# A change to a kernel

A Trainium2 kernel in Tile. Each change is traced through the code before it is run; then its result is given, and at the end why.

## The reference

~~~python
import numpy as np
import jax
import jax.numpy as jnp
def _softmax(x, axis=-1):
    return jax.nn.softmax(x, axis=axis)
def _gelu(x):
    return jax.nn.gelu(x, approximate=True)
def _silu(x):
    return jax.nn.silu(x)
def _sigmoid(x):
    return jax.nn.sigmoid(x)
def _layernorm(x, axis=-1, eps=1e-05):
    m = jnp.mean(x, axis=axis, keepdims=True)
    v = jnp.var(x, axis=axis, keepdims=True)
    return (x - m) / jnp.sqrt(v + eps)
def _scatter_add(tgt, idx, src, axis=0):
    return tgt.at[idx].add(src)
def _segment_sum(src, seg, n):
    return jax.ops.segment_sum(src, seg, n)
kernel_name = 'mk_seq_postln_d1_jaxref_r4_b56138'
def setup_inputs(seed: int=0):
    np.random.seed(seed)
    _w = jnp.asarray
    def _L0_attn_setup():
        import jax, jax.numpy as jnp
        import numpy as np
        import math
        D_MODEL = 512
        NUM_HEADS = 16
        HEAD_DIM = D_MODEL // NUM_HEADS
        key = jax.random.key(seed)
        k_x, k_wqkv, k_bqkv, k_wo, k_bo = jax.random.split(key, 5)
        B, S = (2, 512)
        scale = 1.0 / math.sqrt(D_MODEL)
        return {'x': jax.random.normal(k_x, (B, S, D_MODEL), dtype=jnp.float32), 'w_qkv': jax.random.normal(k_wqkv, (3 * D_MODEL, D_MODEL), dtype=jnp.float32) * scale, 'b_qkv': jax.random.normal(k_bqkv, (3 * D_MODEL,), dtype=jnp.float32) * 0.01, 'w_out': jax.random.normal(k_wo, (D_MODEL, D_MODEL), dtype=jnp.float32) * scale, 'b_out': jax.random.normal(k_bo, (D_MODEL,), dtype=jnp.float32) * 0.01}
    _L0_attn_in = _L0_attn_setup()
    def _L0_ffn_setup():
        import jax, jax.numpy as jnp
        import numpy as np
        ZERO_POINT = 128.0
        def _dequant(wq, scale):
            return (wq.astype(jnp.float32) - ZERO_POINT) * scale[:, None]
        key = jax.random.key(seed)
        ks = jax.random.split(key, 7)
        H, I = (512, 2048)
        B, S = (2, 512)
        hidden_state = jax.random.normal(ks[0], (B, S, H), dtype=jnp.float32)
        gate_w = jax.random.randint(ks[1], (I, H), 0, 64, dtype=jnp.int32)
        up_w = jax.random.randint(ks[2], (I, H), 0, 64, dtype=jnp.int32)
        down_w = jax.random.randint(ks[3], (H, I), 0, 64, dtype=jnp.int32)
        gate_scale = jax.random.uniform(ks[4], (I,), dtype=jnp.float32) * 0.02
        up_scale = jax.random.uniform(ks[5], (I,), dtype=jnp.float32) * 0.02
        down_scale = jax.random.uniform(ks[6], (H,), dtype=jnp.float32) * 0.02
        return {'hidden_state': hidden_state, 'gate_w': gate_w, 'gate_scale': gate_scale, 'up_w': up_w, 'up_scale': up_scale, 'down_w': down_w, 'down_scale': down_scale}
    _L0_ffn_in = _L0_ffn_setup()
    _d = {'L0_attn_x': _L0_attn_in['x'], 'L0_attn_w_qkv': _L0_attn_in['w_qkv'], 'L0_attn_b_qkv': _L0_attn_in['b_qkv'], 'L0_attn_w_out': _L0_attn_in['w_out'], 'L0_attn_b_out': _L0_attn_in['b_out'], 'L0_ffn_gate_w': _L0_ffn_in['gate_w'], 'L0_ffn_gate_scale': _L0_ffn_in['gate_scale'], 'L0_ffn_up_w': _L0_ffn_in['up_w'], 'L0_ffn_up_scale': _L0_ffn_in['up_scale'], 'L0_ffn_down_w': _L0_ffn_in['down_w'], 'L0_ffn_down_scale': _L0_ffn_in['down_scale']}
    _x0 = _d['L0_attn_x']
    _d['L0_attn_x'] = jax.random.normal(jax.random.fold_in(jax.random.key(seed), 1), (4, 512, 512), dtype=_x0.dtype)
    del _x0
    return _d
def reference(L0_attn_x, L0_attn_w_qkv, L0_attn_b_qkv, L0_attn_w_out, L0_attn_b_out, L0_ffn_gate_w, L0_ffn_gate_scale, L0_ffn_up_w, L0_ffn_up_scale, L0_ffn_down_w, L0_ffn_down_scale):
    def _L0_attn_ref(x, w_qkv, b_qkv, w_out, b_out):
        import jax, jax.numpy as jnp
        import numpy as np
        import math
        D_MODEL = 512
        NUM_HEADS = 16
        HEAD_DIM = D_MODEL // NUM_HEADS
        B, S, D = x.shape
        H, Hd = (NUM_HEADS, HEAD_DIM)
        qkv = jnp.einsum('bsd,ed->bse', x, w_qkv) + b_qkv
        qkv = qkv.reshape(B, S, 3, H, Hd)
        q = jnp.transpose(qkv[:, :, 0], (0, 2, 1, 3))
        k = jnp.transpose(qkv[:, :, 1], (0, 2, 1, 3))
        v = jnp.transpose(qkv[:, :, 2], (0, 2, 1, 3))
        scores = jnp.einsum('bhqd,bhkd->bhqk', q, k) / math.sqrt(Hd)
        causal = jnp.triu(jnp.full((S, S), -jnp.inf, dtype=scores.dtype), k=1)
        scores = scores + causal[None, None]
        attn = jax.nn.softmax(scores, axis=-1)
        out = jnp.einsum('bhqk,bhkd->bhqd', attn, v)
        out = jnp.transpose(out, (0, 2, 1, 3)).reshape(B, S, D)
        return jnp.einsum('bsd,ed->bse', out, w_out) + b_out
    def _L0_ffn_ref(hidden_state, gate_w, gate_scale, up_w, up_scale, down_w, down_scale):
        import jax, jax.numpy as jnp
        import numpy as np
        ZERO_POINT = 128.0
        def _dequant(wq, scale):
            return (wq.astype(jnp.float32) - ZERO_POINT) * scale[:, None]
        Wg = _dequant(gate_w, gate_scale)
        Wu = _dequant(up_w, up_scale)
        Wd = _dequant(down_w, down_scale)
        g = jnp.einsum('bsh,ih->bsi', hidden_state, Wg)
        u = jnp.einsum('bsh,ih->bsi', hidden_state, Wu)
        h = jax.nn.silu(g) * u
        return jnp.einsum('bsi,hi->bsh', h, Wd)
    x = L0_attn_x
    x = _layernorm(x + _L0_attn_ref(x, L0_attn_w_qkv, L0_attn_b_qkv, L0_attn_w_out, L0_attn_b_out), axis=-1)
    x = _layernorm(x + _L0_ffn_ref(x, L0_ffn_gate_w, L0_ffn_gate_scale, L0_ffn_up_w, L0_ffn_up_scale, L0_ffn_down_w, L0_ffn_down_scale), axis=-1)
    return x
_drawn_inputs = setup_inputs
def setup_inputs(seed=0):
    import zlib
    import numpy as np
    out = dict(_drawn_inputs(seed))
    spreads = {}
    factors = {}
    for name, (base, spread) in spreads.items():
        noise = np.random.default_rng([zlib.crc32(name.encode()), seed]).standard_normal(out[name].shape)
        drawn = base * np.exp(spread * noise) if base else spread * noise
        out[name] = jnp.asarray(drawn.astype(out[name].dtype))
    for name, factor in factors.items():
        out[name] = (out[name] * factor).astype(out[name].dtype)
    return out
~~~

## The kernel

This version passes the check below. Lines that stand in the diff are not repeated here, as marked.

~~~python
import math
from contextlib import ExitStack
import concourse.bass as bass
import concourse.tile as tile
from concourse import mybir
from concourse.bass import ts
from concourse.masks import make_identity
from concourse._compat import with_exitstack
F32 = mybir.dt.float32
F32R = mybir.dt.float32r
I32 = mybir.dt.int32
AF = mybir.ActivationFunctionType
ALU = mybir.AluOpType
AX = mybir.AxisListType
PSUM = bass.MemoryType.PSUM
EPS = 1e-5
# ... lines 17 to 29 stand in the diff
    b_out: bass.AP,
    gate_wT: bass.AP,
    gate_s: bass.AP,
    up_wT: bass.AP,
    up_s: bass.AP,
    down_wT: bass.AP,
    down_s: bass.AP,
    out: bass.AP,
):
    nc = tc.nc
    P = 128
    B, D, S = xT.shape
    FF = gate_wT.shape[1]
    HD = 32
    NDC = D // P
# ... lines 45 to 121 stand in the diff
            out=sel[96:100], in_=sel[96:100], compare_op=ALU.not_equal, fill=1.0, base=-r,
            pattern=[[-1, 2], [0, S]], channel_multiplier=1,
# ... lines 124 to 454 stand in the diff
    from concourse.bass_utils import run_bass_kernel_spmd
    a = {k: np.asarray(v) for k, v in inputs.items()}
# ... lines 457 to 469 stand in the diff
        "gate_s": a["L0_ffn_gate_scale"].reshape(FF // 128, 128).T,
        "up_wT": a["L0_ffn_up_w"].T,
        "up_s": a["L0_ffn_up_scale"].reshape(FF // 128, 128).T,
        "down_wT": a["L0_ffn_down_w"].T,
        "down_s": a["L0_ffn_down_scale"].reshape(1, D),
    }
    nc = bacc.Bacc("TRN2", target_bir_lowering=False, num_devices=1)
    arrays, args = {}, []
    for name, v in laid.items():
        v = np.ascontiguousarray(v)
        arrays[f"in_{name}_dram"] = v
        args.append(
            nc.dram_tensor(
                f"in_{name}_dram", v.shape, mybir.dt.from_np(v.dtype), kind="ExternalInput"
# ... lines 484 to 490 stand in the diff
~~~

## The check

Each version is built for the chip and then run in the instruction-level simulator with its race detector on. The run must end, and the outputs must be finite and agree with the reference within bounds. A version can fail by a data race, a semaphore race, a deadlock, NaN or inf, wrong values, a read of memory that it has not written, or a refusal by the build. The simulator fills memory that was never written with NaN and refuses most reads of bytes that still belong to an earlier tile. Tile gives a tile its slot at its first write; tiles of one tag take their slots in the order in which the code first writes them, while other ready work may be reordered; a deadlock over slots is found when the kernel is built. The race detector takes semaphore waits and drains, with what follows from them, as order. Queue order serves between TensorE's matmuls and transposes, except in the row-tile case below; on another engine it does not order a compute instruction's write after an earlier compute instruction's read, whatever the distance. It also counts as data races, when nothing orders them, two engines on one PSUM bank and 32-partition quadrant, reads included; two matmuls from different row tiles of one tiling mode into one bank and quadrant; and two Pool instructions in which different Q7 cores both read or both write the same 16 partitions, the cores being counted from each operand's start partition. A wait on an engine's compute instruction covers its earlier compute instructions. Most reads of SBUF or PSUM bytes last written under another tensor's name are refused, padding included.

## Change 1, to the kernel above

~~~diff
--- before.py
+++ after.py
@@ -17,13 +17,25 @@
 ZERO_POINT = 128.0
 MASKED = -3.0e38
 HI, LO = 0, 1
+NBA, NBF = 5, 3
+NKT = 2
+TLS = True
+NU = 71
+GROUP = 4
+PREFETCH = 6
+BACKLOG = 12.0
+CENG = "d"
+SLOT = "Q T0 | V S0 S1 a3 | e T1 | S2 | T2 A0 | S3 A1 | T3 M | A2"
+PHI = ("act", "act", "act", "act")
+PLO = ("pool", "pool", "pool", "pool")
 @with_exitstack
 def tile_attention_ffn_postln(
     ctx: ExitStack,
     tc: tile.TileContext,
     x: bass.AP,
     xT: bass.AP,
-    w_qkvT: bass.AP,
+    w_qkT: bass.AP,
+    w_vT: bass.AP,
     b_qk: bass.AP,
     b_v: bass.AP,
     w_outT: bass.AP,
@@ -45,77 +57,117 @@
     NFC = FF // P
     NT = S // P
     NP = D // (2 * HD)
+    NPAIR = B * NP
     QSCALE = 1.0 / math.sqrt(HD)
+    HALF = P // 2
+    DR = bass.MemoryType.DRAM
     const = ctx.enter_context(tc.tile_pool(name="const", bufs=1))
     small = ctx.enter_context(tc.tile_pool(name="small", bufs=4))
-    ps2 = ctx.enter_context(tc.tile_pool(name="ps2", bufs=2, space=PSUM))
-    ps1 = ctx.enter_context(tc.tile_pool(name="ps1", bufs=4, space=PSUM))
-    dram = ctx.enter_context(tc.tile_pool(name="dram", bufs=1, space=bass.MemoryType.DRAM))
-    def bank(name):
-        return ps1.tile([P, S], F32, tag="b1", name=name)
-    def banks2(name):
-        return ps2.tile([P, 2, S], F32, tag="b2", name=name)
+    work = ctx.enter_context(tc.tile_pool(name="work", bufs=2))
+    ps = ctx.enter_context(tc.tile_pool(name="ps", bufs=1, space=PSUM))
+    dram = ctx.enter_context(tc.tile_pool(name="dram", bufs=1, space=DR))
+    def bank(name, fill=False):
+        return ps.tile([P, S], F32, tag="f" if fill else "a", name=name, bufs=NBF if fill else NBA)
+    def u(name, dt=F32R):
+        return work.tile([P, S], dt, tag="u", name=name, bufs=NU)
     ident = const.tile([P, P], F32, name="ident")
     make_identity(nc, ident)
     ident_r = const.tile([P, P], F32R, name="ident_r")
     nc.vector.tensor_copy(ident_r, ident)
-    mask = const.tile([P, 2, P], F32, name="mask")
+    mask = const.tile([P, S], F32, name="mask")
     nc.gpsimd.memset(mask, 0.0)
     nc.gpsimd.affine_select(
-        out=mask, in_=mask, compare_op=ALU.is_ge, fill=MASKED, base=0,
-        pattern=[[0, 2], [-1, P]], channel_multiplier=1,
+        out=mask[:, S - P :], in_=mask[:, S - P :], compare_op=ALU.is_ge, fill=MASKED, base=0,
+        pattern=[[-1, P]], channel_multiplier=1,
     )
-    eps = const.tile([P, NT], F32, name="eps")
+    eps = const.tile([P, 1], F32, name="eps")
     nc.gpsimd.memset(eps, EPS)
-    neghalf = const.tile([P, NT], F32, name="neghalf")
+    neghalf = const.tile([P, 1], F32, name="neghalf")
     nc.gpsimd.memset(neghalf, -0.5)
-    def wtile(pool, name, **kw):
-        return pool.tile([P, 4, D], F32R, tag="w", name=name, **kw)
-    def u4(name):
-        return const.tile([P, 2, S], F32R, tag="u4", name=name, bufs=17)
-    def stage(name, dt=F32):
-        return const.tile([P, S], dt, tag="stage", name=name, bufs=4)
-    def split(hi, lo, src, hi_eng="pool", lo_eng="pool"):
-        if hi_eng == "pool":
-            nc.gpsimd.tensor_scalar(hi, src, 1.0, 1.0, ALU.mult, ALU.mult)
-        elif hi_eng == "dve":
-            nc.vector.tensor_copy(hi, src)
-        else:
-            nc.scalar.copy(hi, src)
-        if lo_eng == "pool":
-            nc.gpsimd.tensor_tensor(lo, src, hi.bitcast(F32), ALU.subtract)
-        else:
-            nc.vector.tensor_tensor(lo, src, hi.bitcast(F32), ALU.subtract)
-    p1 = tc.tile_pool(name="p1", bufs=2)
-    w1 = p1.__enter__()
-    q_dram = dram.tile([B, NDC, 2, P, S], F32, name="q_dram")
-    k_dram = dram.tile([B, NDC, 2, P, S], F32, name="k_dram")
+    q_dram = dram.tile([B, NDC, 3 * P, S], F32, name="q_dram")
+    k_dram = dram.tile([B, NDC, 3 * P, S], F32, name="k_dram")
+    v_dram = dram.tile([B, NT * 2, P, D], F32, name="v_dram")
+    w_dram = dram.tile([3 * NFC, P, S], F32, name="w_dram")
     x1_dram = dram.tile([B * S, D], F32, name="x1_dram")
     bqk_sb = const.tile([P, 2 * NDC], F32, name="bqk_sb")
-    bv_sb = const.tile([HD, D // HD], F32, name="bv_sb")
-    bo_sb = w1.tile([P, D], F32, name="bo_sb", bufs=1)
-    wqkv = {}
-    def load_w(t, c, src, tiles):
-        s = stage(f"ws_{t}_{c}")
+    bv_sb = const.tile([P, D], F32, name="bv_sb")
+    bo_sb = const.tile([P, D], F32, name="bo_sb")
+    ds_sb = const.tile([P, D], F32, name="ds_sb")
+    gs_sb = const.tile([P, NFC], F32, name="gs_sb")
+    us_sb = const.tile([P, NFC], F32, name="us_sb")
+    gh_sb = const.tile([P, NFC], F32, name="gh_sb")
+    gu_sb = const.tile([P, NFC], F32, name="gu_sb")
+    def to_hi(eng, hi, src):
+        if eng == "pool":
+            nc.gpsimd.tensor_scalar(hi, src, 1.0, 1.0, ALU.mult, ALU.mult)
+        elif eng == "dve":
+            nc.vector.tensor_copy(hi, src)
+        else:
+            nc.scalar.copy(hi, src)
+    def to_lo(eng, lo, src, hi):
+        e = nc.gpsimd if eng == "pool" else nc.vector
+        e.tensor_tensor(lo, src, hi.bitcast(F32), ALU.subtract)
+    def split(name, src, hi_eng, lo_eng):
+        hi, lo = u(f"{name}_hi"), u(f"{name}_lo")
+        to_hi(hi_eng, hi, src)
+        to_lo(lo_eng, lo, src, hi)
+        return hi, lo
+    PAIRS = ((HI, HI), (HI, LO), (LO, HI))
+    ws, xs, done = {}, {}, set()
+    def load_w(t, c, src, engs):
+        s = u(f"ws_{t}_{c}", F32)
         nc.sync.dma_start(s, src)
-        split(tiles[HI][:, c, :], tiles[LO][:, c, :], s, "dve", "dve" if t == 0 else "pool")
-    def weights(t):
-        tiles = [wtile(const, f"wqkv{t}_{h}", bufs=6) for h in (HI, LO)]
-        wqkv[t] = tiles
-        return tiles
-    xs = {}
-    def load_x(b, c, engs=("pool", "pool")):
-        s = stage(f"xs_{b}_{c}")
+        ws[t, c] = split(f"w_{t}_{c}", s, *engs)
+    def load_x(b, c, engs):
+        s = u(f"xs_{b}_{c}", F32)
         nc.sync.dma_start(s, xT[b, ts(c, P), :])
-        t = u4(f"xT_{b}_{c}")
-        split(t[:, HI, :], t[:, LO, :], s, *engs)
-        xs[b, c] = t
-    NKT = 3
-    k_tiles = []
+        xs[b, c] = split(f"x_{b}_{c}", s, *engs)
+    def qk_unit(b, t, hg):
+        a = bank(f"qk_{b}_{t}_{hg}", True)
+        n = 0
+        for c in range(NDC):
+            for hw, hx in PAIRS:
+                nc.tensor.matmul(
+                    a, ws[t, c][hw][:, ts(hg, P)], xs[b, c][hx],
+                    start=(n == 0), stop=(n == 3 * NDC - 1),
+                )
+                n += 1
+        hi, lo = u(f"qkh_{b}_{t}_{hg}"), u(f"qkl_{b}_{t}_{hg}")
+        bias = bqk_sb[:, t * NDC + hg : t * NDC + hg + 1]
+        nc.scalar.activation(hi, a, AF.Identity, bias=bias)
+        nc.vector.scalar_tensor_tensor(lo, a, bias, hi.bitcast(F32), ALU.add, ALU.subtract)
+        done.add(("qk", b, t, hg))
+        dst = (q_dram, k_dram)[t][b, hg].rearrange("(i p) s -> p i s", p=P)
+        twice = hi.bitcast(F32).unsqueeze(1).to_broadcast([P, 2, S])
+        if t == 0:
+            nc.sync.dma_start(dst[:, 0::2, :], twice)
+            nc.sync.dma_start(dst[:, 1, :], lo.bitcast(F32))
+        else:
+            nc.sync.dma_start(dst[:, 0:2, :], twice)
+            nc.sync.dma_start(dst[:, 2, :], lo.bitcast(F32))
+    def v_unit(b, tt):
+        a = bank(f"v_{b}_{tt}", True)
+        n = 0
+        for c in range(NDC):
+            for hx, hw in PAIRS:
+                nc.tensor.matmul(
+                    a, xs[b, c][hx][:, ts(tt, P)], ws[2, c][hw],
+                    start=(n == 0), stop=(n == 3 * NDC - 1),
+                )
+                n += 1
+        v = u(f"v_{b}_{tt}", F32)
+        nc.vector.tensor_tensor(v, a, bv_sb, ALU.add)
+        for l, part in enumerate(split(f"v_{b}_{tt}", v, "act", "pool")):
+            nc.sync.dma_start(v_dram[b, 2 * tt + l], part.bitcast(F32))
+        done.add(("v", b, tt))
+    k_tiles, v_tiles = [], []
     for i in range(NKT):
-        kt = w1.tile([P, 2, S], F32R, name=f"kstack{i}", bufs=1)
-        k_tiles.append(kt)
-    sel = w1.tile([P, 2, S], F32, tag="p", name="sel")
+        k_tiles.append(const.tile([P, 2, S], F32R, name=f"kstack{i}"))
+    for i in range(2):
+        vt = const.tile([P, 2, 2 * NT, HALF], F32R, name=f"vpair{i}")
+        nc.gpsimd.memset(vt.bitcast(F32), 0.0)
+        v_tiles.append(vt)
+    sel = work.tile([P, 2, S], F32, tag="p", name="sel")
     nc.gpsimd.memset(sel[96:100], 0.0)
     for r in (0, 2):
         nc.gpsimd.affine_select(
@@ -124,331 +176,362 @@
         )
     for kt in k_tiles:
         nc.gpsimd.tensor_scalar(kt[96:100], sel[96:100], 1.0, 1.0, ALU.mult, ALU.mult)
-    MM_US = 0.216
-    def qk_unit(b, t, hg):
-        ps = bank(f"qk_{b}_{t}_{hg}")
-        n = 0
-        for c in range(NDC):
-            for hw, hx in ((HI, HI), (HI, LO), (LO, HI)):
-                nc.tensor.matmul(
-                    ps, wqkv[t][hw][:, c, ts(hg, P)], xs[b, c][:, hx, :],
-                    start=(n == 0), stop=(n == 3 * NDC - 1),
-                )
-                n += 1
-        st = u4(f"qks_{b}_{t}_{hg}")
-        bias = bqk_sb[:, t * NDC + hg : t * NDC + hg + 1]
-        nc.scalar.activation(st[:, HI, :], ps, AF.Identity, bias=bias)
-        nc.vector.scalar_tensor_tensor(
-            st[:, LO, :], ps, bias, st[:, HI, :].bitcast(F32), ALU.add, ALU.subtract
+    spread_f = const.tile([8, 4, HD], F32, name="spread_f")
+    nc.gpsimd.memset(spread_f, 0.0)
+    for r in (0, 4):
+        nc.gpsimd.affine_select(
+            out=spread_f, in_=spread_f, compare_op=ALU.not_equal, fill=1.0, base=-r,
+            pattern=[[-1, 4], [0, HD]], channel_multiplier=1,
         )
-        dst = (q_dram, k_dram)[t][b, hg]
-        nc.sync.dma_start(dst.rearrange("l p s -> p l s"), st.bitcast(F32))
-    vs = {}
-    def v_unit(b, tt):
-        ps = bank(f"v_{b}_{tt}")
-        n = 0
-        for c in range(NDC):
-            for hx, hw in ((HI, HI), (HI, LO), (LO, HI)):
-                nc.tensor.matmul(
-                    ps, xs[b, c][:, hx, ts(tt, P)], wqkv[2][hw][:, c, :],
-                    start=(n == 0), stop=(n == 3 * NDC - 1),
-                )
-                n += 1
-        v = u4(f"v_{b}_{tt}").rearrange("p l s -> p (l s)").rearrange(
-            "p (h l d) -> p h l d", l=2, d=HD
-        )
-        ps3 = ps.rearrange("p (h d) -> p h d", d=HD)
-        nc.scalar.copy(v[:, :, HI, :], ps3)
-        nc.vector.tensor_tensor(v[:, :, LO, :], ps3, v[:, :, HI, :].bitcast(F32), ALU.subtract)
-        vs[b, tt] = v
-    qst, kst = {}, {}
+    spread = const.tile([8, 4, HD], F32R, name="spread")
+    nc.gpsimd.tensor_scalar(spread, spread_f, 1.0, 1.0, ALU.mult, ALU.mult)
+    qst, kst, vst = {}, {}, {}
     def load_qk(t):
         b, hp = divmod(t, NP)
-        hg, r0 = hp // 2, (hp % 2) * 2 * HD
-        q = w1.tile([P, 2, S], F32R, tag="qstack", name=f"qst_{t}", bufs=2)
+        need({("qk", b, i, hp // 2) for i in (0, 1)})
+        hg, r0 = hp // 2, (hp % 2) * 2
+        q = work.tile([P, 2, S], F32R, tag="qstack", name=f"qst_{t}", bufs=NKT)
         k = k_tiles[t % NKT]
-        for dst, src, parts in ((q, q_dram, (HI, LO, HI)), (k, k_dram, (HI, HI, LO))):
-            for i, h in enumerate(parts):
-                nc.sync.dma_start(
-                    dst[i * HD : (i + 1) * HD].bitcast(F32),
-                    src[b, hg, h, r0 : r0 + 2 * HD, :].rearrange("(j d) s -> d j s", j=2),
-                )
+        for dst, src in ((q, q_dram), (k, k_dram)):
+            nc.sync.dma_start(
+                dst[0:96].bitcast(F32),
+                src[b, hg].rearrange("(r h) s -> r h s", h=4)[:, r0 : r0 + 2, :],
+            )
         qst[t], kst[t] = q, k
-    nmax, tot = {}, {}
+    def load_v(t):
+        b, hp = divmod(t, NP)
+        need({("v", b, tt) for tt in range(NT)})
+        v = v_tiles[t % 2]
+        for j in range(2):
+            h = 2 * hp + j
+            nc.sync.dma_start(
+                v[:, j].bitcast(F32)[:, :, j * HD : (j + 1) * HD],
+                v_dram[b, :, :, h * HD : (h + 1) * HD].rearrange("c p d -> p c d"),
+            )
+        vst[t] = v
+    mx, tot, rt = {}, {}, {}
     def s_unit(t, qt):
         n = (qt + 1) * P
         if qt == 0:
-            nmax[t] = small.tile([P, NT, 2], F32, tag="nmax", name=f"nmax_{t}")
+            mx[t] = small.tile([P, NT, 2], F32, tag="mx", name=f"mx_{t}")
             tot[t] = small.tile([P, NT, 2], F32, tag="tot", name=f"tot_{t}")
         if qt < 2:
-            sc = bank(f"sc_{t}_{qt}")[:, : 2 * n].rearrange("p (j n) -> p j n", j=2)
-        else:
-            sc = banks2(f"sc_{t}_{qt}")[:, :, :n]
+            a = bank(f"sc_{t}_{qt}")
+            sc = [a[:, j * n : (j + 1) * n] for j in range(2)]
+        else:
+            sc = [bank(f"sc_{t}_{qt}_{j}")[:, :n] for j in range(2)]
         for j in range(2):
             nc.tensor.matmul(
-                sc[:, j, :], qst[t][0:96, j, ts(qt, P)], kst[t][0:96, j, :n],
-                start=True, stop=True,
-            )
-        nc.vector.tensor_tensor(sc[:, :, ts(qt, P)], sc[:, :, ts(qt, P)], mask, ALU.add)
-        nm = nmax[t][:, qt, :]
-        nc.vector.tensor_reduce(nm, sc, AX.X, ALU.max, negate=True)
+                sc[j], qst[t][0:96, j, ts(qt, P)], kst[t][0:96, j, :n], start=True, stop=True
+            )
+        for j in range(2):
+            nc.vector.tensor_tensor_reduce(
+                sc[j], sc[j], mask[:, S - n :], 1.0, MASKED, ALU.add, ALU.max,
+                mx[t][:, qt, j : j + 1],
+            )
         nms = small.tile([P, 2], F32, tag="nms", name=f"nms_{t}_{qt}")
-        nc.vector.tensor_scalar(nms, nm, QSCALE, None, ALU.mult)
+        nc.vector.tensor_scalar(nms, mx[t][:, qt, :], -QSCALE, None, ALU.mult)
         for j in range(2):
             nc.scalar.activation(
-                sc[:, j, :], sc[:, j, :], AF.Exp, bias=nms[:, j : j + 1], scale=QSCALE,
+                sc[j], sc[j], AF.Exp, bias=nms[:, j : j + 1], scale=QSCALE,
                 accum_out=tot[t][:, qt, j : j + 1],
             )
-    def lse_unit(t):
-        ln = small.tile([P, NT, 2], F32, tag="ln", name=f"ln_{t}")
-        nc.scalar.activation(ln, tot[t], AF.Ln)
-        a = small.tile([P, NT, 2], F32, tag="lse", name=f"lse_{t}")
-        nc.vector.scalar_tensor_tensor(a, ln, -1.0 / QSCALE, nmax[t], ALU.mult, ALU.add)
-        ahl = small.tile([P, NT, 2, 2], F32R, tag="lsehl", name=f"lsehl_{t}")
-        nc.vector.tensor_copy(ahl[:, :, HI, :], a)
-        nc.vector.tensor_tensor(ahl[:, :, LO, :], a, ahl[:, :, HI, :].bitcast(F32), ALU.subtract)
-        ps = bank(f"lset_{t}")
+    def rows(name, hl, k):
+        a = bank(name)
         for qt in range(NT):
-            nc.tensor.transpose(
-                ps[0:4, ts(qt, P)].bitcast(F32R),
-                ahl[:, qt, :, :].rearrange("p l j -> p (l j)"), ident_r,
-            )
-        for j in range(2):
-            nc.scalar.copy(qst[t][96:100, j, :], ps[0:4, :])
-    pT = {}
+            nc.tensor.transpose(a[0:k, ts(qt, P)].bitcast(F32R), hl[:, qt], ident_r)
+        return a
+    def max_unit(t):
+        hl = small.tile([P, NT, 2, 2], F32R, tag="mhl", name=f"mhl_{t}")
+        nc.vector.tensor_scalar(hl[:, :, HI, :], mx[t], -1.0, None, ALU.mult)
+        nc.vector.scalar_tensor_tensor(
+            hl[:, :, LO, :], mx[t], -1.0, hl[:, :, HI, :].bitcast(F32), ALU.mult, ALU.subtract
+        )
+        a = rows(f"mrow_{t}", hl.rearrange("p t l j -> p t (l j)"), 4)
+        for j in range(2):
+            nc.scalar.copy(qst[t][96:100, j, :], a[0:4, :])
+    pT, avs = {}, {}
     def st_unit(t, kc):
         n = S - kc * P
         if kc >= 2:
-            st = bank(f"st_{t}_{kc}")[:, : 2 * n].rearrange("p (j n) -> p j n", j=2)
-        else:
-            st = banks2(f"st_{t}_{kc}")[:, :, :n]
+            a = bank(f"st_{t}_{kc}")
+            st = [a[:, j * n : (j + 1) * n] for j in range(2)]
+        else:
+            st = [bank(f"st_{t}_{kc}_{j}")[:, :n] for j in range(2)]
+        p = work.tile([P, 2, S], F32, tag="p", name=f"p_{t}_{kc}")[:, :, :n]
         for j in range(2):
             nc.tensor.matmul(
-                st[:, j, :], kst[t][0:100, j, ts(kc, P)], qst[t][0:100, j, kc * P :],
+                st[j], kst[t][0:100, j, ts(kc, P)], qst[t][0:100, j, kc * P :],
                 start=True, stop=True,
             )
-        p = w1.tile([P, 2, S], F32, tag="p", name=f"p_{t}_{kc}")[:, :, :n]
-        nc.scalar.activation(p, st, AF.Exp, scale=QSCALE)
+        if kc >= 2:
+            nc.scalar.activation(
+                p, a[:, : 2 * n].rearrange("p (j n) -> p j n", j=2), AF.Exp, scale=QSCALE
+            )
+        else:
+            for j in range(2):
+                nc.scalar.activation(p[:, j, :], st[j], AF.Exp, scale=QSCALE)
         nc.gpsimd.affine_select(
             out=p[:, :, :P], in_=p[:, :, :P], compare_op=ALU.is_ge, fill=0.0, base=0,
             pattern=[[0, 2], [1, P]], channel_multiplier=-1,
         )
-        hl = w1.tile([P, 2, 2, n], F32R, tag=f"pT{kc}", name=f"pT_{t}_{kc}", bufs=1)
-        split(hl[:, HI], hl[:, LO], p, "dve", "pool")
+        hl = work.tile([P, 2, 2, n], F32R, tag=f"pT{kc}", name=f"pT_{t}_{kc}", bufs=1)
+        to_hi(PHI[kc], hl[:, HI], p)
+        to_lo(PLO[kc], hl[:, LO], p, hl[:, HI])
         pT[t, kc] = hl
-    oT = {}
-    oT_f = {}
-    def av_unit(t, j):
-        b, hp = divmod(t, NP)
-        h = 2 * hp + j
-        hg = h // 4
-        av = bank(f"av_{t}_{j}")
-        n = 0
-        for kc in range(NT):
+    def av_unit(t, kc):
+        if kc == 0:
+            avs[t] = bank(f"av_{t}")
+        hl = pT.pop((t, kc))
+        for j in range(2):
             for l in (HI, LO):
                 nc.tensor.matmul(
-                    av[0:64, kc * P :],
-                    vs[b, kc][:, h, :, :].rearrange("p l d -> p (l d)"),
-                    pT[t, kc][:, l, j, :],
-                    start=(n == 0), stop=(n == 2 * NT - 1),
+                    avs[t][:, kc * P :], vst[t][:, j, 2 * kc : 2 * kc + 2, :].rearrange("p l d -> p (l d)"), hl[:, l, j, :],
+                    start=(kc == j == l == 0), stop=(kc == NT - 1 and j == l == 1),
                 )
-                n += 1
-        low = w1.tile([HD, S], F32, tag="vlow", name=f"vlow_{t}_{j}")
-        nc.scalar.copy(low, av[HD : 2 * HD, :])
-        if h % 4 == 0:
-            oT_f[b, hg] = w1.tile([P, S], F32, tag="oTf", name=f"oTf_{b}_{hg}")
+    oT, oT_f = {}, {}
+    def end_unit(t):
+        b, hp = divmod(t, NP)
+        hg, odd = hp // 2, hp % 2
+        a = avs.pop(t)
+        low = u(f"vlow_{t}", F32)
+        nc.scalar.copy(low[0:HALF], a[HALF:P, :])
+        if not odd:
+            oT_f[b, hg] = u(f"oTf_{b}_{hg}", F32)
+            rt[b, hg] = small.tile([P, NT, 4], F32, tag="rt", name=f"rt_{b}_{hg}")
         o = oT_f[b, hg]
-        r = (h % 4) * HD
-        nc.vector.scalar_tensor_tensor(
-            o[r : r + HD, :], av[0:HD, :], bv_sb[:, h : h + 1], low, ALU.add, ALU.add
+        nc.vector.tensor_tensor(
+            o[odd * HALF : (odd + 1) * HALF], a[0:HALF, :], low[0:HALF], ALU.add
         )
-        if h % 4 == 3:
-            t4 = u4(f"oT_{b}_{hg}")
-            split(t4[:, HI, :], t4[:, LO, :], o)
-            oT[b, hg] = t4
+        r = rt[b, hg]
+        nc.vector.reciprocal(r[:, :, 2 * odd : 2 * odd + 2], tot[t])
+        if odd:
+            hl = small.tile([P, NT, 2, 4], F32R, tag="rhl", name=f"rhl_{b}_{hg}")
+            nc.vector.tensor_copy(hl[:, :, HI, :], r)
+            nc.vector.tensor_tensor(
+                hl[:, :, LO, :], r, hl[:, :, HI, :].bitcast(F32), ALU.subtract
+            )
+            a = rows(f"rrow_{t}", hl.rearrange("p t l j -> p t (l j)"), 8)
+            r8 = u(f"r8_{t}")
+            nc.scalar.copy(r8[0:8], a[0:8, :])
+            nc.tensor.matmul(
+                a, spread.rearrange("r h d -> r (h d)"), r8[0:8], start=True, stop=True
+            )
+            nc.vector.tensor_tensor(o, a, o, ALU.mult)
+            oT[b, hg] = split(f"oT_{b}_{hg}", o, "pool", "pool")
     def layernorm(tag, dst, src):
         st = small.tile([P, 6], F32, tag="st", name=f"st_{tag}")
         nc.vector.bn_stats(st, src)
         mv = small.tile([P, 2], F32, tag="mv", name=f"mv_{tag}")
         nc.vector.bn_aggr(mv, st)
         var = small.tile([P, 1], F32, tag="var", name=f"var_{tag}")
-        nc.gpsimd.tensor_tensor(var, mv[:, 1:2], eps[:, 0:1], ALU.add)
+        nc.gpsimd.tensor_tensor(var, mv[:, 1:2], eps, ALU.add)
         rstd = small.tile([P, 1], F32, tag="rstd", name=f"rstd_{tag}")
-        nc.gpsimd.tensor_tensor(rstd, var, neghalf[:, 0:1], ALU.pow)
+        nc.gpsimd.tensor_tensor(rstd, var, neghalf, ALU.pow)
         nc.vector.tensor_scalar(dst, src, mv[:, 0:1], rstd, ALU.subtract, ALU.mult)
+    X1 = {}
     def out_unit(b, tt):
-        xt = w1.tile([P, D], F32, tag="xres", name=f"xres_{b}_{tt}")
-        nc.sync.dma_start(xt, x[ts(b * NT + tt, P), :])
-        nc.gpsimd.tensor_tensor(xt, xt, bo_sb, ALU.add)
-        ps = bank(f"op_{b}_{tt}")
+        t = u(f"xres_{b}_{tt}", F32)
+        nc.sync.dma_start(t, x[ts(b * NT + tt, P), :])
+        nc.gpsimd.tensor_tensor(t, t, bo_sb, ALU.add)
+        a = bank(f"op_{b}_{tt}", True)
         n = 0
         for c in range(NDC):
-            for ho, hw in ((HI, HI), (HI, LO), (LO, HI)):
+            for ho, hw in PAIRS:
                 nc.tensor.matmul(
-                    ps, oT[b, c][:, ho, ts(tt, P)], wo[hw][:, c, :],
+                    a, oT[b, c][ho][:, ts(tt, P)], ws[3, c][hw],
                     start=(n == 0), stop=(n == 3 * NDC - 1),
                 )
                 n += 1
-        nc.vector.tensor_tensor(xt, ps, xt, ALU.add)
-        layernorm(f"a{b}_{tt}", xt, xt)
-        nc.sync.dma_start(x1_dram[ts(b * NT + tt, P), :], xt)
-    tiles = weights(0)
+        nc.vector.tensor_tensor(t, a, t, ALU.add)
+        layernorm(f"a{b}_{tt}", t, t)
+        nc.sync.dma_start(x1_dram[ts(b * NT + tt, P), :], t)
+        X1[b, tt] = t
+    def w_source(i):
+        kind, fc = divmod(i, NFC)
+        if kind == 2:
+            return down_wT[ts(fc, P), :]
+        return (gate_wT, up_wT)[kind][:, ts(fc, P)].rearrange("(c p) n -> p c n", p=P)
+    def load_wf(b, i):
+        w = u(f"w_{b}_{i}")
+        if b > 0:
+            nc.sync.dma_start(w.bitcast(F32), w_dram[i])
+            return w
+        s = u(f"wi_{i}", I32)
+        nc.sync.dma_start(s if i >= 2 * NFC else s.rearrange("p (c n) -> p c n", n=P), w_source(i))
+        if CENG[i % len(CENG)] == "d":
+            nc.vector.tensor_scalar(w, s, -ZERO_POINT, None, ALU.add)
+        else:
+            nc.gpsimd.tensor_scalar(w, s, -ZERO_POINT, 1.0, ALU.add, ALU.mult)
+        nc.sync.dma_start(w_dram[i], w.bitcast(F32))
+        return w
+    NG = NFC // GROUP
+    w_order = []
+    for g in range(NG):
+        for fc in range(g * GROUP, (g + 1) * GROUP):
+            w_order += [fc, NFC + fc]
+        w_order += [2 * NFC + fc for fc in range(g * GROUP, (g + 1) * GROUP)]
+    w_stream = [(b, i) for b in range(B) for i in w_order]
+    wf = {}
+    w_pos = [0]
+    def prefetch(b, i):
+        upto = b * len(w_order) + w_order.index(i) + PREFETCH
+        while w_pos[0] < min(upto + 1, len(w_stream)):
+            bb, ii = w_stream[w_pos[0]]
+            wf[bb, ii] = load_wf(bb, ii)
+            w_pos[0] += 1
+    x1T = {}
+    def x1T_unit(b, c):
+        a = bank(f"tx_{b}_{c}", True)
+        for tt in range(NT):
+            nc.tensor.transpose(a[:, ts(tt, P)], X1[b, tt][:, ts(c, P)], ident)
+        hi, lo = u(f"x1h_{b}_{c}"), u(f"x1l_{b}_{c}")
+        nc.scalar.copy(hi, a)
+        to_lo("dve", lo, a, hi)
+        x1T[b, c] = hi, lo
+    gate_ps, hs = {}, {}
+    def gate_unit(b, fc, up):
+        i = fc + (NFC if up else 0)
+        prefetch(b, i)
+        a = bank(f"gu_{b}_{i}", True)
+        w = wf.pop((b, i))
+        n = 0
+        for c in range(NDC):
+            for l in (HI, LO):
+                nc.tensor.matmul(
+                    a, w[:, ts(c, P)], x1T[b, c][l], start=(n == 0), stop=(n == 2 * NDC - 1)
+                )
+                n += 1
+        if not up:
+            th = u(f"th_{b}_{fc}", F32)
+            nc.scalar.activation(th, a, AF.Tanh, scale=gh_sb[:, fc : fc + 1])
+            nc.vector.scalar_tensor_tensor(th, th, 1.0, a, ALU.add, ALU.mult)
+            gate_ps[b, fc] = th
+        else:
+            h = u(f"h_{b}_{fc}", F32)
+            nc.vector.scalar_tensor_tensor(
+                h, a, gu_sb[:, fc : fc + 1], gate_ps.pop((b, fc)), ALU.mult, ALU.mult
+            )
+            hs[b, fc] = split(f"h_{b}_{fc}", h, "act", "pool")
+    ys = {}
+    def down_unit(b, g, tt):
+        fcs = range(g * GROUP, (g + 1) * GROUP)
+        for fc in fcs:
+            prefetch(b, 2 * NFC + fc)
+        a = bank(f"dn_{b}_{g}_{tt}", True)
+        n = 0
+        for fc in fcs:
+            for l in (HI, LO):
+                nc.tensor.matmul(
+                    a, hs[b, fc][l][:, ts(tt, P)], wf[b, 2 * NFC + fc],
+                    start=(n == 0), stop=(n == 2 * GROUP - 1),
+                )
+                n += 1
+        if g == 0:
+            y = u(f"y_{b}_{tt}", F32)
+            nc.scalar.copy(y, a)
+            ys[b, tt] = y
+            return
+        y = ys[b, tt]
+        nc.vector.tensor_tensor(y, a, y, ALU.add)
+        if g == NG - 1:
+            nc.gpsimd.tensor_tensor(y, y, ds_sb, ALU.mult)
+            nc.gpsimd.tensor_tensor(y, y, X1[b, tt], ALU.add)
+            layernorm(f"f{b}_{tt}", y, y)
+            nc.sync.dma_start(out[ts(b * NT + tt, P), :], y)
+    def ffn_units(b):
+        units = [(0.5, lambda c=c: x1T_unit(b, c)) for c in range(NDC)]
+        for g in range(NG):
+            for fc in range(g * GROUP, (g + 1) * GROUP):
+                units += [(1.73, lambda fc=fc, up=up: gate_unit(b, fc, up)) for up in (0, 1)]
+            units += [(0.43 * GROUP, lambda g=g, tt=tt: down_unit(b, g, tt)) for tt in range(NT)]
+        return units
     for c in range(NDC):
-        load_w(0, c, w_qkvT[ts(c, P), 0:D], tiles)
-        load_x(0, c, ("dve", "dve"))
+        load_w(0, c, w_qkT[ts(c, P), 0:D], ("act", "dve"))
+        load_x(0, c, ("dve", "pool"))
     nc.sync.dma_start(bqk_sb, b_qk)
-    for t in (1, 2):
-        tiles = weights(t)
+    for c in range(NDC):
+        load_w(1, c, w_qkT[ts(c, P), D : 2 * D], ("act", "dve"))
+    for c in range(NDC):
+        load_w(2, c, w_vT[ts(c, P), :], ("act", "dve"))
+    nc.sync.dma_start(bv_sb, b_v.partition_broadcast(P))
+    def late_loads():
+        nc.sync.dma_start(bo_sb, b_out.partition_broadcast(P))
+        nc.sync.dma_start(ds_sb, down_s.partition_broadcast(P))
+        nc.sync.dma_start(gs_sb, gate_s)
+        nc.sync.dma_start(us_sb, up_s)
+        nc.vector.tensor_scalar(gh_sb, gs_sb, 0.5, None, ALU.mult)
+        nc.vector.tensor_tensor(gu_sb, gh_sb, us_sb, ALU.mult)
         for c in range(NDC):
-            load_w(t, c, w_qkvT[ts(c, P), t * D : (t + 1) * D], tiles)
-    nc.sync.dma_start(bv_sb, b_v)
-    nc.sync.dma_start(bo_sb, b_out.partition_broadcast(P))
-    wo = [w1.tile([P, 4, D], F32R, name=f"wo{h}", bufs=1) for h in (HI, LO)]
-    def load_wo():
-        for c in range(NDC):
-            load_w(3, c, w_outT[ts(c, P), :], wo)
-    def qkv_units(b):
-        u = []
-        if b > 0:
-            u.append((0, lambda: [load_x(b, c) for c in range(NDC)]))
-        for hg in range(NDC):
-            for t in range(2):
-                u.append((2.6, lambda t=t, hg=hg: qk_unit(b, t, hg)))
-            u.append((2.6, lambda tt=hg: v_unit(b, tt)))
-        return u
+            load_w(3, c, w_outT[ts(c, P), :], ("act", "pool"))
+    def qk_units(b, hgs):
+        return [(2.6, lambda t=t, hg=hg: qk_unit(b, t, hg)) for hg in hgs for t in range(2)]
+    def v_units(b):
+        return [(2.6, lambda tt=tt: v_unit(b, tt)) for tt in range(NT)]
     fill = []
     def filler(us):
         while fill and us > 0:
             w, f = fill.pop(0)
             f()
             us -= w
-    for _, f in qkv_units(0):
+    def need(units):
+        while units - done:
+            fill.pop(0)[1]()
+    for _, f in qk_units(0, [0]) + v_units(0):
         f()
-    load_wo()
-    NPAIR = B * NP
+    fill += qk_units(0, [1, 2, 3])
+    for b in range(1, B):
+        fill.append((0, lambda b=b: [load_x(b, c, ("act", "pool")) for c in range(NDC)]))
+        fill += qk_units(b, [0]) + v_units(b) + qk_units(b, [1, 2, 3])
+    late_loads()
     load_qk(0)
+    load_v(0)
     load_qk(1)
-    for t in range(NPAIR + 2):
+    for qt in range(NT):
+        s_unit(0, qt)
+    max_unit(0)
+    NSUB = len(SLOT.split("|"))
+    def end(t):
+        end_unit(t)
         b, hp = divmod(t, NP)
-        if hp == 0 and b + 1 < B:
-            fill += qkv_units(b + 1)
-        if hp == 2 and b > 0:
-            for tt in range(NT):
-                fill.insert(2 * tt, (2.6, lambda b=b, tt=tt: out_unit(b - 1, tt)))
-        share = sum(w for w, _ in fill) / max(1, (NP - hp) if b < B else 1)
-        s = t < NPAIR
-        st = 0 <= t - 1 < NPAIR
-        av = 0 <= t - 2
-        if av:
-            av_unit(t - 2, 0)
-        if s:
-            s_unit(t, 0)
-            s_unit(t, 1)
-        filler(share / 4)
-        if av:
-            av_unit(t - 2, 1)
-        if st:
-            lse_unit(t - 1)
-        if s:
-            s_unit(t, 2)
-        filler(share / 4)
-        if st:
-            st_unit(t - 1, 0)
-            st_unit(t - 1, 1)
-        if s:
-            s_unit(t, 3)
-        filler(share / 4)
-        if st:
-            st_unit(t - 1, 2)
-            st_unit(t - 1, 3)
-        if t + 2 < NPAIR:
-            load_qk(t + 2)
-        filler(share / 4)
-    for tt in range(NT):
-        out_unit(B - 1, tt)
-    p1.__exit__(None, None, None)
-    w2 = ctx.enter_context(tc.tile_pool(name="p2", bufs=2))
-    gs_sb = w2.tile([P, NFC], F32, name="gs_sb", bufs=1)
-    nc.sync.dma_start(gs_sb, gate_s)
-    us_sb = w2.tile([P, NFC], F32, name="us_sb", bufs=1)
-    nc.sync.dma_start(us_sb, up_s)
-    ds_sb = w2.tile([P, D], F32, name="ds_sb", bufs=1)
-    nc.sync.dma_start(ds_sb, down_s.partition_broadcast(P))
-    wf = {}
-    for i, (name, g) in enumerate(
-        [("g", 0), ("u", 0), ("g", 1), ("u", 1), ("g", 2), ("u", 2), ("g", 3), ("u", 3)]
-        + [("d", g) for g in range(4)]
-    ):
-        w = wtile(const, f"w{name}{g}", bufs=6) if i < 6 else wtile(w2, f"w{name}{g}", bufs=6)
-        for c in range(4):
-            s = stage(f"wi_{name}{g}{c}", I32)
-            if name == "d":
-                src = down_wT[ts(4 * g + c, P), :]
-            else:
-                src = {"g": gate_wT, "u": up_wT}[name][ts(c, P), ts(g, D)]
-            nc.sync.dma_start(s, src)
-            nc.vector.tensor_scalar(w[:, c, :], s, -ZERO_POINT, None, ALU.add)
-        wf[name, g] = w
-    X1, x1T = {}, {}
-    def transpose_x1(b):
-        for tt in range(NT):
-            X1[b, tt] = w2.tile([P, D], F32, tag="x1", name=f"x1_{b}_{tt}", bufs=4)
-            nc.sync.dma_start(X1[b, tt], x1_dram[ts(b * NT + tt, P), :])
-        for c in range(NDC):
-            tp = bank(f"tx_{b}_{c}")
-            for tt in range(NT):
-                nc.tensor.transpose(tp[:, ts(tt, P)], X1[b, tt][:, ts(c, P)], ident)
-            t = w2.tile([P, 2, S], F32R, tag="x1T", name=f"x1T_{b}_{c}", bufs=4)
-            nc.scalar.copy(t[:, HI, :], tp)
-            nc.vector.tensor_tensor(t[:, LO, :], tp, t[:, HI, :].bitcast(F32), ALU.subtract)
-            x1T[b, c] = t
-    def gate_up(b):
-        hs = []
-        for fc in range(NFC):
-            ps = banks2(f"gu_{b}_{fc}")
-            for i, name in enumerate(("g", "u")):
-                n = 0
-                for c in range(NDC):
-                    for h in (HI, LO):
-                        nc.tensor.matmul(
-                            ps[:, i, :], wf[name, fc // 4][:, c, ts(fc % 4, P)], x1T[b, c][:, h, :],
-                            start=(n == 0), stop=(n == 2 * NDC - 1),
-                        )
-                        n += 1
-            g = stage(f"g_{b}_{fc}")
-            nc.scalar.activation(g, ps[:, 0, :], AF.Silu, scale=gs_sb[:, fc : fc + 1])
-            hf = stage(f"hf_{b}_{fc}")
-            nc.vector.scalar_tensor_tensor(
-                hf, ps[:, 1, :], us_sb[:, fc : fc + 1], g, ALU.mult, ALU.mult
-            )
-            h = u4(f"h_{b}_{fc}")
-            split(h[:, HI, :], h[:, LO, :], hf, "act", "dve")
-            hs.append(h)
-        return hs
-    def down(b, hs):
-        for tt in range(NT):
-            ps = bank(f"dn_{b}_{tt}")
-            n = 0
-            for fc in range(NFC):
-                for h in (HI, LO):
-                    nc.tensor.matmul(
-                        ps, hs[fc][:, h, ts(tt, P)], wf["d", fc // 4][:, fc % 4, :],
-                        start=(n == 0), stop=(n == 2 * NFC - 1),
-                    )
-                    n += 1
-            t = w2.tile([P, D], F32, tag="y", name=f"y_{b}_{tt}")
-            nc.vector.tensor_tensor(t, ps, ds_sb, ALU.mult)
-            x1 = stage(f"x1r_{b}_{tt}")
-            nc.sync.dma_start(x1, x1_dram[ts(b * NT + tt, P), :])
-            nc.vector.tensor_tensor(t, t, x1, ALU.add)
-            layernorm(f"f{b}_{tt}", t, t)
-            nc.sync.dma_start(out[ts(b * NT + tt, P), :], t)
-    transpose_x1(0)
-    for b in range(B):
-        hs = gate_up(b)
-        if b + 1 < B:
-            transpose_x1(b + 1)
-        down(b, hs)
+        if hp == NP - 1:
+            fill[0:0] = [(2.6, lambda tt=tt: out_unit(b, tt)) for tt in range(NT)]
+            fill.extend(ffn_units(b))
+    for t in range(NPAIR):
+        b, hp = divmod(t, NP)
+        nxt = t + 1 < NPAIR
+        for i, ops in enumerate(SLOT.split("|")):
+            for op in ops.split():
+                k = op[0]
+                n = int(op[1]) if len(op) > 1 else 0
+                if k == "S" and nxt:
+                    s_unit(t + 1, n)
+                elif k == "M" and nxt:
+                    max_unit(t + 1)
+                elif k == "T":
+                    st_unit(t, n)
+                elif k == "A":
+                    av_unit(t, n)
+                elif k == "E":
+                    end(t)
+                elif k == "a" and t > 0:
+                    av_unit(t - 1, n)
+                elif k == "e" and t > 0:
+                    end(t - 1)
+                elif k == "Q" and t + 2 < NPAIR:
+                    load_qk(t + 2)
+                elif k == "V" and nxt:
+                    load_v(t + 1)
+            left = 0 if b == 0 else BACKLOG
+            steps = (NP - hp) * NSUB - i
+            filler(max(0, sum(w for w, _ in fill) - left) / steps)
+    for op in SLOT.replace("|", " ").split():
+        if op[0] == "a":
+            av_unit(NPAIR - 1, int(op[1]))
+        elif op[0] == "e":
+            end(NPAIR - 1)
+    for _, f in fill:
+        f()
 def kernel(**inputs):
     import numpy as np
     import concourse.bacc as bacc
@@ -457,13 +540,17 @@
     x = a["L0_attn_x"]
     B, S, D = x.shape
     FF = a["L0_ffn_gate_w"].shape[0]
-    b_qkv = a["L0_attn_b_qkv"]
+    w_qkv, b_qkv = a["L0_attn_w_qkv"], a["L0_attn_b_qkv"]
+    def by_dim(v):
+        v = v[: 2 * D].reshape(2 * D // 128, 4, 32, -1)
+        return v.transpose(0, 2, 1, 3).reshape(2 * D, -1)
     laid = {
         "x": x.reshape(B * S, D),
         "xT": x.transpose(0, 2, 1),
-        "w_qkvT": a["L0_attn_w_qkv"].T,
-        "b_qk": b_qkv[: 2 * D].reshape(2 * D // 128, 128).T,
-        "b_v": b_qkv[2 * D :].reshape(D // 32, 32).T,
+        "w_qkT": by_dim(w_qkv).T,
+        "w_vT": w_qkv[2 * D :].T,
+        "b_qk": by_dim(b_qkv).reshape(2 * D // 128, 128).T,
+        "b_v": b_qkv[2 * D :].reshape(1, D),
         "w_outT": a["L0_attn_w_out"].T,
         "b_out": a["L0_attn_b_out"].reshape(1, D),
         "gate_wT": a["L0_ffn_gate_w"].T,
@@ -484,7 +571,7 @@
             ).ap()
         )
     args.append(nc.dram_tensor("out_0_dram", (B * S, D), F32, kind="ExternalOutput").ap())
-    with tile.TileContext(nc) as tc:
+    with tile.TileContext(nc, schedule_with_timeline_sim=TLS) as tc:
         tile_attention_ffn_postln(tc, *args)
     r = run_bass_kernel_spmd(nc, [arrays], core_ids=[0])
     return r.results[0]["out_0_dram"].reshape(B, S, D)
~~~

### Trace

1. The diff, in order.
   - Constants: `NBA, NBF = 5, 3`, `NKT = 2`, `NU = 71`, `PREFETCH = 6`, and a `SLOT` string that orders the units of one pair.
   - Pools: PSUM tags "a" (5 banks) and "f" (3), one SBUF tag "u" of [128, 512] 4-byte tiles, pool `work`.
   - Mask widened to [128, 512]; DRAM tensors `q_dram`, `k_dram` (3P rows), `v_dram`, `w_dram`.
   - `qk_unit`, `v_unit`: operands go through DRAM; V bias is added early.
   - `k_tiles` (NKT constants), `v_tiles` (2 constants, zeroed), `spread` [8, 128].
   - `load_qk`, `load_v`, `s_unit`, `max_unit`, `st_unit`, `av_unit`, `end_unit`: attention with normalisation at the end.
   - FFN in groups of 4, tanh form of silu, weights cached in `w_dram`.
   - Main loop over `SLOT`; host layout `by_dim`; the scheduler flag `TLS`.

2. Space. PSUM: 5 + 3 = 8 banks of 2 KiB, the whole of it. SBUF per partition: "u" 71 × 2048 = 145408. Constants: 1024 (two identities) + 2048 (mask) + 64 + 32 + 6144 (three broadcasts) + 256 + 8192 (kstack) + 8192 (vpair) + 1024 (spread) = 26976. `work`: p 8192, qstack 8192, pT 8192 + 6144 + 4096 + 2048 = 20480, together 36864. `small`: ten tags, 480 bytes × 4 = 1920. The sum is 211168, and the Trainium skill's SBUF page gives about 208 KiB usable (212992). It fits by about 1,700 bytes.

3. Layout of Q and K. `by_dim` turns each 128-row group into d*4 + h. `dst` puts copy i at row i*128 + p, so q holds hi, lo, hi and k holds hi, hi, lo. In `load_qk`, `"(r h) s -> r h s"` with h=4 gives r = i*32 + d, 96 rows, and the slice takes two heads. The product is hi·hi + lo·hi + hi·lo. The bias is permuted the same way. This is right.

4. Scores. `mask[:, S - n :]` ends in the triangle, so for qt=0 it is the last 128 columns and for qt=3 all 512; the diagonal block meets the triangle each time. The reduction takes one PSUM input and one SBUF input, which is legal for VectorE. `max_unit` writes rows 96:100 of qst with -max as hi and lo, and `sel` in kt[96:100] picks per head. Sound as arithmetic.

5. AV arithmetic. Columns outside `j * HD` stay zero from the memset, so both heads accumulate into one bank with one start at kc=j=l=0, which covers all 512 columns and 128 rows. Rows 0:64 are hi, 64:128 lo; `end_unit` adds them. `spread` has ones at r=j and r=4+j, so reciprocals reach the proper 32 rows. Closed.

6. Slots of "u": does any phase exceed 71 in code order? In batch 0 `left` is 0, so all 109.2 of fill drains there: 32 weight tiles + 8 xs + at most 8 oT and oTf plus transients, near 52. Later: 8 output weights, 8 oT, 4 to 8 X1, 8 x1T, 8 hs, 4 y, about 11 prefetched weights, again near 55. Tag "a" holds one av plus at most two. No cycle here.

7. Constant K tiles: does each pair's K survive until its last reader? `load_qk(t)` uses `k = k_tiles[t % NKT]` with NKT = 2. Before the loop, pair 0 fills k_tiles[0], pair 1 fills k_tiles[1], and `s_unit(0, ...)` reads kst[0]. At t=0 the first token is Q: `load_qk(t + 2)` is `load_qk(2)`, and 2 % 2 = 0, so the DMA writes k_tiles[0][0:96] with pair 2. The next token is T0: `st_unit(0, 0)` reads `kst[t][0:100, j, ts(kc, P)]`, which is k_tiles[0]. In code order the write precedes that read, and Tile keeps read-after-write in code order. So the recomputed scores of pair 0 are Q of pair 0 against K of pair 2, offset by the maximum of pair 0 and divided by the sum of pair 0.

8. A middle trip, t=10: Q loads pair 12 into k_tiles[0], where pair 10 lay, and T0 to T3 of pair 10 then read pair 12. The last trips, t=30 and 31, have `t + 2 < NPAIR` false and read their own K. Thirty of the 32 pairs are wrong. `sel` rows 96:100 are untouched.

9. Does this become a deadlock instead? `qstack` has 2 slots, and pair 2's q needs the slot of pair 0, freed only by `st_unit(0, 3)`. That unit needs the k DMA of pair 2, not its q DMA. The k DMA is a separate instruction into an already placed constant tile; it waits only for `s_unit(0)` to have read and for `k_dram`, and is ready work that may go ahead. Thus st_unit(0) runs, the q slot frees, and q of pair 2 follows. No cycle among the dependences; only a scheduler that never passes a waiting DMA on the SP queue would stop here.

10. V tiles, the same question. `SLOT` has "V S0 S1 a3". At t=1, V runs `load_v(2)` into v_tiles[0]; a3 then runs `av_unit(0, 3)`, reading vst[0], also v_tiles[0]. So key chunk 3 of pair 0 is weighted with V of pair 2. This repeats for pairs 0 to 29 and is a second, independent error.

11. Are the results finite? Scaled scores have spread near one, so exp of a mismatched score minus another maximum stays small; no overflow follows. For query 0 the true weight is 1, whereas the computed one is exp of a difference of unrelated scores over tot = 1, an error of the order of V itself. The layer norm does not remove it.

12. FFN, briefly. gh = 0.5·gs, gu = 0.5·gs·us, h = up·gu·(tanh + 1)·a equals silu(g)·u. Down partial sums add into y, then ds and X1. `w_dram` is written in batch 0 before it is read. No fault.

13. Weighing. The K overwrite and the V overwrite are fixed by code order, so they hold on every schedule and are tracked as ordinary dependences, hence no race. The qstack wait leaves a small chance of a stop at the build. The forecast is finite, wrong outputs.

Verdict before the run: it gives wrong values (chance of passing: 3 in 100).

### Result

The version produced NaN or inf.

~~~text
NonfiniteError: dt.float32@st_6_0_0_2055_set:[[512, 128], [1, 512]]_acted has 3 nonfinite elements, 0.00457763671875%
~~~

## Trying a fix

Step 7 found it: `st_6_0_0` is pair 6, chunk 0, head 0, multiplied with pair 8's keys under pair 6's maximum. Its Exp left 3 of 65536 elements nonfinite, so step 11's bound fails. Both loads must follow their buffers' last readers, V included (step 10); no space is needed.

~~~diff
--- before.py
+++ after.py
@@ -26,5 +26,5 @@
 BACKLOG = 12.0
 CENG = "d"
-SLOT = "Q T0 | V S0 S1 a3 | e T1 | S2 | T2 A0 | S3 A1 | T3 M | A2"
+SLOT = "T0 | S0 S1 a3 V | e T1 | S2 | T2 A0 | S3 A1 | T3 Q M | A2"
 PHI = ("act", "act", "act", "act")
 PLO = ("pool", "pool", "pool", "pool")
~~~

With `Q` behind `T3`, pair t's four st units have read K before pair t+2 replaces it; `S0` of the next trip then finds K loaded. `V` behind `a3` does the same for values. Buffers and the 211168-byte total stay as they were, and the q slot is already free in code order. The remaining risk is a fault hidden until now: the estimated peak of tag "u", or values further down the layer. Chance of passing: 84 in 100.

The patched version passed the check.

The run confirms that moving both loads behind their last readers gives a passing check; neither move was run alone, so the `V` move is not proven by itself. On a chip the patched version was not run. The patch cures the fault: the K load now comes after `T3` and the V load after `a3`, as two tiles each require. The q load had to wait for the last st unit before the patch too, for its slot (step 9). `NKT = 3` is another place: with `qstack` following it, 8192 bytes more against about 1,700 spare.

## Why change 1 failed

The rule: a tile reused by index gives a later reader whatever code order wrote last, and a subtracted maximum keeps an exponential finite only while no score lies far above it. Before the change `load_qk(t + 2)` stood after the st units of pair t - 1, the previous owner of its K tile among three, and V had a tile per batch and token block.

Why this mismatch overflows likely lies in the inputs. If JAX makes entry 1 of `split(key, 5)` equal `fold_in(key, 1)` and draws the same leading values from one key whatever the shape (neither was run), batch 0 of x repeats the Q weight rows, up to the factor `scale`, and batch 1 the K rows. For d below 32, query 384+d of pair 6 and key d of pair 8 then each hold about 22.6 in dimension d, so their scaled score is about 512/sqrt(32) = 90.5, near fp32 exp's limit of about 88.7 before the maximum is subtracted. A positive maximum brings a typical one below the limit, so only those from larger than usual rows would pass it, which fits 3 elements and not 32.

A chip would compute wrong attention too, by the code's order.

The trace in hindsight. Steps 7, 8 and 10 found both overwrites. Step 11 went wrong: "Scaled scores have spread near one, so exp of a mismatched score minus another maximum stays small". It took x and the weights for independent draws and took every pair alike. Step 13's forecast of finite outputs rests on it and is false too.

Two printed places called for a check. `setup_inputs` draws x from `fold_in(jax.random.key(seed), 1)` beside `split(key, 5)`, with the same seed. And `divmod(t, NP)` makes the last two pairs of each batch but the final one borrow K from the next batch; the worked trips of steps 7 and 8 stay within one batch. Step 11 should at least have noted that `st_unit` has no bound on its exponent once the maximum belongs to other keys.

The message does not concern step 10's V fault; the patched version removes it with `S0 S1 a3 V`. The sums of step 2 recount correctly.

To carry over. When a reused buffer makes an exponential take scores and a maximum from different data, do not call the result finite from the nominal spread: trace which batch each operand comes from, the borrowings across a batch boundary included, and whether the inputs' random keys are independent.
